# A change to a kernel

A Trainium2 kernel in raw Bass. Each change is traced through the code before it is run; then its result is given, and at the end why.

## The inputs

The reference program's inputs, by name, type and shape:

~~~text
x: float32 [3125, 128]
src: int32 [100000]
dst: int32 [100000]
edge_type_200: int32 [100000]
edge_weight1: float32 [100000, 1]
L0_gnn_V1: float32 [8, 128, 128]
L0_gnn_comp1: float32 [200, 8]
L0_gnn_loop1: float32 [128, 128]
L0_gnn_bias1: float32 [128]
L0_gnn_V2: float32 [8, 128, 128]
L0_gnn_comp2: float32 [200, 8]
L0_gnn_loop2: float32 [128, 128]
L0_gnn_bias2: float32 [128]
L1_gnn_W1: float32 [128, 128]
L1_gnn_b1: float32 [128]
L1_gnn_W2: float32 [128, 128]
L1_gnn_b2: float32 [128]
~~~

## The kernel

This version passes the check below. Parts that the changes do not touch are left out, as marked.

~~~python
from contextlib import ExitStack
import concourse.bass as bass
import numpy as np
from concourse import mybir
ALU = mybir.AluOpType
ACT = mybir.ActivationFunctionType
AX = mybir.AxisListType
F32, F16, BF16, I32 = mybir.dt.float32, mybir.dt.float16, mybir.dt.bfloat16, mybir.dt.int32
P = 128
N, D, E, R, NB = 3125, 128, 100000, 200, 8
GROUPS = -(-N // P)
LAST_ROWS = N - (GROUPS - 1) * P
# ... lines 13 to 57 left out
ET = 8
ET_CHUNKS = TILES // ET
RH = R // 2
# ... lines 61 to 63 left out
def after(eng, sem, value):
    if isinstance(value, int) and value <= 0:
        return
    eng.wait_ge(sem, value)
# ... lines 68 to 72 left out
    def __init__(self, eng, sem, base=0):
        self.eng, self.sem, self.at, self.count = eng, sem, base, 0
# ... lines 75 to 78 left out
def semaphore(nc, t, ctx, name):
    if t.second_branch and t.numbers:
        return ctx.enter_context(nc.semaphore(name, num=t.numbers.pop()))
    made = ctx.enter_context(nc.semaphore(name))
    if t.first_branch:
        t.numbers.append(made.num)
    return made
# ... lines 86 to 91 left out
def prepare(nc, io, t):
    x, src, dst, norm = io["x"], io["src"], io["dst"], io["edge_weight1"]
    with ExitStack() as ctx:
        sb = lambda n, s, d: ctx.enter_context(nc.sbuf_tensor("pre_" + n, s, d))
        sem = lambda n: ctx.enter_context(nc.semaphore("pre_" + n))
# ... lines 97 to 112 left out
        comp = sb("comp", [RH, 2, 2 * NB], F32)
        rest = sb("rest", [RH, 2, 2 * NB], F32)
# ... lines 115 to 118 left out
        pads_set, consts_set = sem("pads_set"), sem("consts_set")
# ... lines 120 to 137 left out
        def _(sp):
# ... lines 139 to 149 left out
            for l, name in enumerate(("L0_gnn_comp1", "L0_gnn_comp2")):
                for h in range(2):
                    sp.dma_start(comp[:, h, l * NB:(l + 1) * NB], io[name][h * RH:(h + 1) * RH, :]).then_inc(comp_in, 16)
# ... lines 153 to 167 left out
        def _(act):
# ... lines 169 to 171 left out
            def relu(c):
                act.wait_ge(scale_ready, c + 1)
                for g in range(c * XG, (c + 1) * XG):
                    ins = nc.scalar.activation(t.H[:, g, :], t.X[:, g, :], ACT.Relu, bias=shift[:, g:g + 1],
                                               scale=rstd[:, g:g + 1])
# ... lines 177 to 191 left out
        def _(pool):
# ... lines 193 to 197 left out
            g.memset(t.ident[:, :], 0.0).then_inc(consts_set, 1)
            g.memset(t.ones[:, :], 1.0).then_inc(consts_set, 1)
            g.memset(t.zero16[:, :], 0.0).then_inc(consts_set, 1)
            g.memset(t.ones16[:, :], 1.0).then_inc(consts_set, 1)
            g.memset(start[:, :], 0.0).then_inc(consts_set, 1)
            g.memset(half_lo[:, :], 0.0).then_inc(consts_set, 1)
            g.memset(wrong[:, :], 0.0).then_inc(consts_set, 1)
            g.memset(edges[:, :, :], 0.0).then_inc(consts_set, 1)
            pool.wait_ge(consts_set, 8)
            g.affine_select(out=t.ident[:, :], in_=t.ident[:, :], compare_op=ALU.not_equal, fill=1.0, base=0,
                            pattern=[[-1, P]], channel_multiplier=1).then_inc(consts_set, 1)
            pool.wait_ge(consts_set, 9)
            g.tensor_copy(t.ident16[:, :], t.ident[:, :]).then_inc(consts_set, 1)
            io_ = lambda out, pattern, base=0, cm=0: g.iota(out, pattern=pattern, base=base, channel_multiplier=cm,
                                                           allow_small_or_imprecise_dtypes=True).then_inc(consts_set, 1)
            io_(t.iota[:, :], [[1, KEYS]])
            io_(t.iota128[:, :], [[1, P]])
# ... lines 215 to 220 stand in the diff
            io_(copy_base[:, :, 1:CPG, 1], [[P, GROUPS], [0, CPG - 1]], base=-MARGIN + P)
            pool.wait_ge(dst_in, 48)
            g.tensor_copy(dst_f[:, :, :], raw_dst[:, :, :]).then_inc(dstf_ready, 1)
            pool.wait_ge(src_in, 48)
            g.tensor_copy(src_f[:, :, :], raw_src[:, :, :]).then_inc(srcf_ready, 1)
            pool.wait_ge(h_out, GROUPS // XG * 16)
            pool.wait_ge(idx_table_ready, 1)
            for i in range(FIRST_TILES):
                if i % CHUNK == 0 and i >= 2 * CHUNK:
                    pool.wait_ge(t.first_in[i // CHUNK % 2], i // CHUNK // 2 * CHUNK * 16)
                g.indirect_dma_start(t.ring[:, i, :], None, t.h1_dram,
                                     bass.IndirectOffsetOnAxis(ap=t.idx[:, i:i + 1], axis=0)).then_inc(t.first_in[i // CHUNK % 2], 16)
        @block.tensor
        def _(pe):
            m = nc.tensor
            def turn(blocks, ps_pair, done):
                for c in range(RAW):
# ... lines 238 to 243 left out
            pe.wait_ge(consts_set, 5)
# ... lines 245 to 252 left out
        def _(dve):
            v = nc.vector
            k = Chain(dve, ve)
            def finish_scale(c):
                cols = slice(c * XG, (c + 1) * XG)
                dve.wait_ge(sd_ready, c + 1)
                k.link(v.reciprocal(rstd[:, cols], rstd[:, cols]))
                v.scalar_tensor_tensor(out=shift[:, cols], in0=mv[:, cols, 0], scalar=-1.0, in1=rstd[:, cols],
                                       op0=ALU.mult, op1=ALU.mult).then_inc(scale_ready, 1)
            for c in range(GROUPS // XG):
                groups = range(c * XG, (c + 1) * XG)
                dve.wait_ge(x_in[c], 32 if c == GROUPS // XG - 1 else 16)
                for g in groups:
                    ins = v.bn_stats(stats[:, g, :], t.X[:, g, :])
                k.link(ins)
                for g in groups:
                    ins = v.bn_aggr(mv[:, g, :], stats[:, g, :])
                k.link(ins)
                v.tensor_scalar(rstd[:, c * XG:(c + 1) * XG], mv[:, c * XG:(c + 1) * XG, 1], EPS, None, ALU.add).then_inc(var_ready, 1)
                if c:
                    finish_scale(c - 1)
            finish_scale(GROUPS // XG - 1)
            dve.wait_ge(src_t, 1)
            v.tensor_copy(t.idx[:, 0:4 * P], ps_src[0][:, :])
# ... lines 277 to 283 stand in the diff
            dve.wait_ge(dst_t, 1)
            last = dst_f[:, RAW - 1, :]
            k.link(v.scalar_tensor_tensor(out=last, in0=last, scalar=float(PAD_DST - 1), in1=last, op0=ALU.is_lt, op1=ALU.mult))
            k.link(v.tensor_reduce(t_max[:, :], dst_f[:, :, :], AX.X, ALU.max))
            v.tensor_tensor(diag[1][:, :, :], t.ident[:, :].unsqueeze(1).to_broadcast(cols),
                            t_max[:, :].unsqueeze(2).to_broadcast(cols), ALU.mult).then_inc(high_ready, 1)
            k.link(v.tensor_single_scalar(ia[:, :], t.idx[:, :], 7, ALU.logical_shift_right))
            v.tensor_copy(fa[:, :], ia[:, :])
            dve.wait_ge(low_done, 1)
            v.tensor_copy(lowest[:, 0:4 * P], ps_low[0][:, :])
            k.link(v.tensor_copy(lowest[:, 4 * P:TILES], ps_low[1][:, 0:TILES - 4 * P]))
            by_chunk = lambda ap: ap.rearrange("p (c i) -> p c i", i=CHUNK)
            k.link(v.tensor_copy(start[:, 1:CHUNKS], by_chunk(lowest[:, :])[:, 1:CHUNKS, 0]))
            spread = lambda ap, parts: ap.unsqueeze(2).to_broadcast([parts, CHUNKS, CHUNK])
            by_half = lambda ap: ap.rearrange("p (h i) -> p h i", i=HALF)
            k.link(v.tensor_copy(half_lo[:, 1:HALVES], by_half(lowest[:, :])[:, 1:HALVES, 0]))
            k.link(v.scalar_tensor_tensor(out=by_half(n0[:, :]), in0=half_lo[:, 0:HALVES].unsqueeze(2).to_broadcast([P, HALVES, HALF]),
                                          scalar=float(HALF_MAX_AT), in1=by_half(lowest[:, :]), op0=ALU.add, op1=ALU.min))
# ... lines 302 to 305 left out
            v.scalar_tensor_tensor(out=t.key[:, :], in0=fa[:, :], scalar=float(TW), in1=t.rel[:, :], op0=ALU.mult, op1=ALU.add)
# ... lines 307 to 321 left out
            for i in reversed(range(HALF)):
                k.link(v.scalar_tensor_tensor(out=words_f[:, :, 0:2], in0=upper, scalar=float(1 << AT_BITS), in1=fours[:, :, :, i], op0=ALU.mult, op1=ALU.add))
                k.link(v.scalar_tensor_tensor(out=words_f[:, :, 2], in0=halves, scalar=float(1 << HALF_BITS), in1=half_at[:, :, i], op0=ALU.mult, op1=ALU.add))
# ... lines 325 to 351 left out
                                   op0=ALU.add, op1=ALU.is_gt)
            v.tensor_tensor(flags(f + 2, CHUNKS - 1), high_c[:, 0:CHUNKS - 1, CHUNK - 2], begin[:, 1:CHUNKS], ALU.is_ge)
            v.scalar_tensor_tensor(out=flags(f + 3, GROUPS - 1), in0=by_group[:, 0:GROUPS - 1, CPG - 1], scalar=float(-NODES),
                                   in1=nodes32[:, 0:GROUPS - 1, CPG - 1], op0=ALU.add, op1=ALU.is_gt)
            side = wrong[:, (f + 3) * CHUNKS + GROUPS:(f + 3) * CHUNKS + 2 * GROUPS]
            v.scalar_tensor_tensor(out=side, in0=by_group[:, :, 1], scalar=float(NODES), in1=nodes32[:, :, 1], op0=ALU.add, op1=ALU.is_lt)
            v.tensor_single_scalar(wrong[:, 2 * TILES + 4 * CHUNKS - 1:2 * TILES + 4 * CHUNKS], begin[:, CHUNKS - 1:CHUNKS],
                                   float(N - CN), ALU.is_lt)
            half_begin, high_h, n0_h = half_lo[0:1, :], by_half(high), by_half(n0_row)
            f += 4
            v.scalar_tensor_tensor(out=wrong[:, f * CHUNKS:f * CHUNKS + HALVES], in0=high_h[:, :, HALF - 1], scalar=float(1 - TW),
                                   in1=n0_h[:, :, HALF - 1], op0=ALU.add, op1=ALU.is_ge)
            v.scalar_tensor_tensor(out=flags(f + 2, HALVES - 1), in0=half_begin[:, 1:HALVES], scalar=float(-HN),
                                   in1=half_begin[:, 0:HALVES - 1], op0=ALU.add, op1=ALU.is_gt)
            v.tensor_tensor(wrong[:, (f + 4) * CHUNKS:(f + 4) * CHUNKS + CHUNKS - 1], high_c[:, 0:CHUNKS - 1, HALF - 2],
                            half_begin.rearrange("p (c h) -> p c h", h=2)[:, 0:CHUNKS - 1, 1], ALU.is_ge)
            k.link(v.tensor_single_scalar(wrong[:, (f + 5) * CHUNKS - 1:(f + 5) * CHUNKS], half_begin[:, HALVES - 1:HALVES],
                                          float(N - HN), ALU.is_lt))
# ... lines 370 to 375 stand in the diff
            k.link(v.tensor_tensor(rest[:, :, :], rest[:, :, :], t.comp[:, :, 1, :], ALU.subtract))
            k.link(v.tensor_copy(t.comp[:, :, 2, :], rest[:, :, :]))
class Coefficients:
    def __init__(self, nc, io, t, ctx, name):
        self.nc, self.io, self.t = nc, io, t
        sem = lambda n: semaphore(nc, t, ctx, f"{name}_{n}")
        self.etype = ctx.enter_context(nc.sbuf_tensor(f"{name}_types", [RH, 2, ET * P], BF16))
        self.onehot = ctx.enter_context(nc.sbuf_tensor(f"{name}_onehot", [RH, 2, 2, ET * P], BF16))
# ... lines 384 to 389 stand in the diff
        count = ET * P if not isinstance(m, int) else min(ET * P, E - m * ET * P)
        rows = self.t.types_dram.rearrange("(a n) -> a n", a=1)
        eng.dma_start(self.etype[:, s % 2, 0:count], rows[:, bass.ds(m * ET * P, count)].to_broadcast([RH, count]))\
           .then_inc(self.etype_in[s], 16)
    def make_onehot(self, eng, m, quarter_m, s):
        after(eng, self.product_done, m - 1)
        eng.wait_ge(self.etype_in[s], (quarter_m + 1) * 16)
        for h in range(2):
# ... lines 398 to 403 stand in the diff
        for e in range(ET):
            for h in range(2):
                ins = self.nc.tensor.matmul(self.ps[:, e * 6 * NB:(e + 1) * 6 * NB], self.onehot[:, s, h, e * P:(e + 1) * P],
                                            flat(self.t.comp[:, h, :, :]), start=(h == 0), stop=(h == 1))
        ins.then_inc(self.product_done, 1)
    def scale(self, eng, m, slot=None):
        eng.wait_ge(self.product_done, m + 1)
        self.nc.vector.tensor_reduce(self.summed[:, :, :], self.ps[:, 0:ET * 6 * NB].rearrange("p (e c n) -> p e n c", c=3, n=2 * NB),
                                     AX.X, ALU.add).then_inc(self.sum_ready, 1)
        eng.wait_ge(self.sum_ready, m + 1)
        for l in range(2):
            into = self.t.coef[l][:, bass.ds(m * ET if l or slot is None else slot * ET, ET), :]
            ins = self.nc.vector.tensor_tensor(into,
                                               self.summed[:, :, :].rearrange("p e (l b) -> p l e b", l=2)[:, l, :, :],
                                               self.t.norm[:, bass.ds(m * ET, ET)].unsqueeze(2).to_broadcast([P, ET, NB]), ALU.mult)
        ins.then_inc(self.coef_ready, 1)
class Finish:
    def __init__(self, nc, t, ctx, name, layer, whole=True):
        self.nc, self.t, self.layer, self.in_chunks = nc, t, layer, not whole
        sb = lambda n, s, d: ctx.enter_context(nc.sbuf_tensor(f"{name}_{n}", s, d))
        sem = lambda n: semaphore(nc, t, ctx, f"{name}_{n}")
# ... lines 425 to 456 left out
    def pe_turn(self, pe, g):
        after(pe, self.hT_ready, g)
        pe.wait_ge(self.staged, g + 1)
        self.nc.tensor.transpose(self.ps_h[:, 0:P], self.h_stage[:, :], self.t.ident[:, :]).then_inc(self.turned, 1)
    def pe_out(self, pe, g, ZT):
        t, m = self.t, self.nc.tensor
        if self.bank(g) is self.ps_o:
            after(pe, self.h_new if self.layer == 0 else self.parts_ready, g)
# ... lines 465 to 485 left out
    def act_relu(self, act, g, rows_dram):
        self.hold(act, self.out_done, g + 1)
        self.nc.scalar.activation(one(self.t.H, g), self.bank(g)[:, 0:P], ACT.Relu).then_inc(self.h_new, 1)
# ... lines 489 to 509 left out
    def dve_x(self, dve, g):
        t, v = self.t, self.nc.vector
        self.k = Chain(dve, self.chain, 8 * g)
        after(dve, self.xs_kept, g)
# ... lines 514 to 521 left out
    def dve_norm(self, dve, g):
# ... lines 523 to 525 left out
        v.tensor_scalar(t.dinv[:, bass.ds(g, 1)], self.roots[:, 1:2], 1.0, None, ALU.mult)
        k.link(v.tensor_scalar(self.r[:, :], self.xs[:, :], self.mv[:, 0:1], self.roots[:, 0:1], ALU.subtract, ALU.mult))
        v.tensor_scalar(self.hn[:, :], self.r[:, :], 0.0, None, ALU.max).then_inc(self.hn_ready, 1)
    def dve_parts(self, dve, g):
        t, v, k = self.t, self.nc.vector, Chain(dve, self.chain, 8 * g + 4)
        after(dve, self.parts_kept, g if self.in_chunks else 2 * g)
        dve.wait_ge(self.w1_done, g + 1)
        k.link(v.tensor_scalar(self.hp[:, :], self.bank(g)[:, P:2 * P], self.roots[:, 1:2], None, ALU.mult))
        split(v, k, self.hp, self.r, self.parts, self.parts_ready)
        assert self.k.count == 4 and k.count == 4
def split(v, k, whole, r, parts, done):
    k.link(v.tensor_scalar(parts[:, 0, :], whole[:, :], 1.0, None, ALU.mult))
    k.link(v.tensor_tensor(r[:, :], whole[:, :], parts[:, 0, :], ALU.subtract))
    k.link(v.tensor_scalar(parts[:, 1, :], r[:, :], 1.0, None, ALU.mult))
    v.tensor_tensor(parts[:, 2, :], r[:, :], parts[:, 1, :], ALU.subtract).then_inc(done, 1)
def relational_layer(nc, io, t, layer, rows_in, rows_out):
    name = f"rel{layer}"
    with ExitStack() as ctx:
        sb = lambda n, s, d: ctx.enter_context(nc.sbuf_tensor(f"{name}_{n}", s, d))
        sem = lambda n: semaphore(nc, t, ctx, f"{name}_{n}")
# ... lines 546 to 560 left out
        if layer == 0:
# ... lines 562 to 568 left out
            co = Coefficients(nc, io, t, ctx, name)
# ... lines 570 to 586 left out
        AHEAD = 6
# ... lines 588 to 606 left out
        def makes(g, j):
            return layer == 0 and not (isinstance(g, int) and g * CPG + j + AHEAD >= ET_CHUNKS)
# ... lines 609 to 635 left out
        def _(pool):
# ... lines 637 to 640 left out
            def half_way(c):
                at = c - LEAD
                if layer == 0:
                    hold(pool, co.product_done, at + (AHEAD + 1) if not (isinstance(c, int) and at + (AHEAD + 1) > ET_CHUNKS) else ET_CHUNKS)
# ... lines 645 to 664 left out
            def ahead_of(c, h):
                if layer == 0:
                    begun = {(5, 0): 1, (5, 1): 3, (6, 0): 5, (6, 1): 6, (7, 0): 7, (7, 1): 8}
                    hold(pool, co.product_done, begun.get((c, h), 0))
# ... lines 669 to 693 left out
        if layer == 0:
            @block.sync
            def _(sp):
                for m in range(AHEAD):
                    co.load(sp, m, m % 4)
                def load_sources(g, j):
                    k, s = number(g + 1, j), j // 2
                    after(sp, pick_ready, 2 * k - 2)
# ... lines 702 to 707 left out
                def group(g, parity):
                    for j in range(chunks_of(g)):
                        if makes(g, j):
                            co.load(sp, g * CPG + (j + AHEAD), (j + AHEAD) % 4)
# ... lines 712 to 720 left out
        else:
            @block.sync
            def _(sp):
                def load_sources(k, s):
                    after(sp, pick_ready, 2 * (k - (SOURCES - 1)))
# ... lines 726 to 748 left out
                        if isinstance(here, int) and 2 * QUADS - 4 < here < UNITS - 1:
                            load_early(here + 1, (here + 1) % 2)
                for k in range(SOURCES - 1):
                    load_sources(k, k)
                sp.wait_ge(roots_kept, 1)
                sp.dma_start(t.root_dram[:, :], roots_t).then_inc(roots_out, 16)
                sp.wait_ge(roots_out, 16)
                groups(sp, group)
                for q in range(2):
                    sp.wait_ge(early_done, UNITS - 1 + q + EARLY_BIAS)
                    s = (UNITS + q) % 2
                    sp.dma_start(t.early_slots[s][:, :, 0:LAST_BLOCKS, :].rearrange("p n b d -> p n (b d)"),
                                 t.A_dram[q * QUAD:(q + 1) * QUAD, :, PASSES * PASS * P:].rearrange("n p d -> p n d")).then_inc(t.last_in[q], 16)
        @block.vector
        def _(dve):
            v = nc.vector
            if layer == 0:
# ... lines 766 to 775 stand in the diff
                                nodes.unsqueeze(1).to_broadcast(shape), ALU.is_equal).then_inc(match_ready, 1)
            def build_lo(c, s):
                after(dve, m_free, c)
                shape = [P, CHUNK, P]
                v.tensor_tensor(lo[s][:, :, :], lows.unsqueeze(1).to_broadcast(shape),
                                t.src_lo[:, bass.ds(c * CHUNK, CHUNK)].unsqueeze(2).to_broadcast(shape), ALU.is_equal)
            def build_keys(c, s):
                shape = [P, CHUNK, KEYS]
                v.tensor_tensor(M[s][:, :, :], keys.unsqueeze(1).to_broadcast(shape),
                                t.key[:, bass.ds(c * CHUNK, CHUNK)].unsqueeze(2).to_broadcast(shape), ALU.is_equal).then_inc(m_ready, 1)
            def weigh(c, s, slot=0):
                after(dve, edges_done, c - 1)
                if layer == 0:
                    dve.wait_ge(co.coef_ready, c + 1)
                dve.wait_ge(match_ready, c + 1)
                shape = [P, CHUNK, NB, TW]
                first = slot * CHUNK if layer == 0 else c * CHUNK
                v.tensor_tensor(C[s][:, :, :, :], match[s].unsqueeze(2).to_broadcast(shape),
                                t.coef[layer][:, bass.ds(first, CHUNK), :].unsqueeze(3).to_broadcast(shape), ALU.mult).then_inc(c_ready, 1)
            def split_rows(k, pieces):
                for g0 in (piece * SPLIT_GROUPS for piece in pieces):
                    part = lambda i: h_parts[:, g0:g0 + SPLIT_GROUPS, i, :]
                    whole = t.H[:, g0:g0 + SPLIT_GROUPS, :]
                    k.link(v.tensor_scalar(part(0), whole, 1.0, None, ALU.mult))
                    k.link(v.tensor_tensor(h_rest, whole, part(0), ALU.subtract))
                    k.link(v.tensor_scalar(part(1), h_rest, 1.0, None, ALU.mult))
                    v.tensor_tensor(part(2), h_rest, part(1), ALU.subtract).then_inc(split_done, 1)
            split_chains = Chain(dve, split_chain)
            def make_pick(c, s, turn, halves=(0, 1)):
                for h in halves:
# ... lines 806 to 808 left out
                    after(dve, picked, 2 * c + (h - 1))
# ... lines 810 to 816 left out
            def keep_early(u):
# ... lines 818 to 821 left out
                if not isinstance(u, int) or u < QUADS:
                    dve.wait_ge(row_in, (u + 1) * 16)
                    v.scalar_tensor_tensor(out=into, in0=root_row[:, 0:cols], scalar=t.bias_col[:, 0:1], in1=ps_early[:, 0:cols],
                                           op0=ALU.mult, op1=ALU.add).then_inc(early_kept, 1)
# ... lines 826 to 828 left out
            def sum_degrees(q, parity):
                dve.wait_ge(a_kept, (q * CPG + (CPG + 1)) * 2 if not is_group(q, GROUPS - 1) else HALVES)
                after(dve, deg_done, q)
                v.tensor_reduce(deg_sum[:, :], A[parity][:, :, MARGIN:MARGIN + P].rearrange("p b n -> p n b"), AX.X, ALU.add).then_inc(deg_summed, 1)
            def fold_degrees(q, parity):
                dve.wait_ge(a_out, (q + 1) * 16)
                after(dve, deg_done, q)
                k = Chain(dve, deg_chain, 4 * q)
                blocks = lambda b0, b1: A[parity][:, b0:b1, MARGIN:MARGIN + P]
                for n in (12, 6, 3):
                    k.link(v.tensor_tensor(blocks(0, n), blocks(0, n), blocks(n, 2 * n), ALU.add))
                k.link(v.tensor_tensor(blocks(0, 2), blocks(0, 2), A[parity][:, 2:SRC_BLOCKS:SRC_BLOCKS - 3, MARGIN:MARGIN + P], ALU.add))
                v.tensor_tensor(deg_sum[:, :], A[parity][:, 0, MARGIN:MARGIN + P], A[parity][:, 1, MARGIN:MARGIN + P], ALU.add).then_inc(deg_summed, 1)
            def keep_deg(q):
                dve.wait_ge(deg_done, q + 1)
                v.tensor_scalar(t.deg[:, bass.ds(q, 1)], fin.ps_h[:, 2 * P:2 * P + 1], 1.0, None, ALU.mult).then_inc(deg_kept, 1)
            if layer == 1:
                dve.sem_inc(early_kept, EARLY_BIAS)
                v.tensor_scalar(roots, t.deg[:, :], 1.0, None, ALU.add).then_inc(plus_ready, 1)
                make_pick(0, 0, 0)
                split_rows(split_chains, range(GROUPS // SPLIT_GROUPS))
                match_nodes(0, 0)
                weigh(0, 0)
                keep_picked(0, 0, CHUNK - 1)
                make_pick(1, 1, 0)
            def group(g, parity):
# ... lines 855 to 862 stand in the diff
                        weigh(c, s, parity * CPG + j)
                        build_keys(c, s)
                        if is_first and j < 3:
                            split_rows(split_chains, ((0, 1), (2, 3), (4,))[j])
                        if j % 2 == 0:
                            behind = (g, 1) if j == 2 else (g - 1, 3)
                            if not (isinstance(g, int) and not first_picks(c - 1)):
                                keep_picked(number(*behind), 0, (parity * CPG + j - 1) % SLOTS_RING * CHUNK + CHUNK - 1)
                            if not (isinstance(g, int) and not first_picks(c + 1)):
                                make_pick(number(g, j + 1), j // 2, g - 1, (1,))
                        else:
                            ahead = (g, 3) if j == 1 else (g + 1, 1)
                            if not (isinstance(g, int) and not first_picks(c + 2)):
                                make_pick(number(*ahead), ahead[1] // 2, ahead[0] - 1, (0,))
                    if layer == 1 and j == 2 and not is_first:
                        fin.dve_x(dve, g - 1)
                    if layer == 1 and j == 3 and not is_first:
                        fin.dve_norm(dve, g - 1)
# ... lines 881 to 890 left out
                    if layer == 0 and not (isinstance(c, int) and c + AHEAD - 1 >= ET_CHUNKS):
                        co.scale(dve, c + (AHEAD - 1), (parity * CPG + j + AHEAD - 1) % COEF_RING)
                    if layer == 0 and j == 2 and not is_first:
                        fold_degrees(g - 1, 1 - parity)
                    if layer == 0 and j == 3 and not is_first:
# ... lines 896 to 920 left out
        def _(pe):
# ... lines 922 to 937 left out
            if layer == 0:
                for m in range(AHEAD):
                    co.multiply(pe, m, m % 2)
# ... lines 941 to 959 left out
            def sum_slab(c, s, at):
                keyed = lambda s, i: M[s][:, i, :].rearrange("p (a w) -> p a w", w=TW)
                half_at = (at[0:HALF], at[PE_ROW:PE_ROW + HALF])
                for h in range(2):
                    into = half_bank(ps_a[h])
                    after(pe, a_kept, 2 * c + (h - 1))
# ... lines 966 to 988 left out
            def next_bank(c, s):
                after(pe, zt_kept, c)
# ... lines 991 to 994 left out
            def degrees(q):
                pe.wait_ge(deg_summed, q + 1)
                after(pe, deg_kept, q)
                pe.wait_ge(fin.h_new, min(q + 2, GROUPS) if isinstance(q, int) and q >= GROUPS - 2 else q + 1)
                m_.matmul(fin.ps_h[:, 2 * P:2 * P + 1], deg_sum[:, :], t.ones[:, 0:1], start=True, stop=True).then_inc(deg_done, 1)
            def turn(g):
                if layer == 0:
                    after(pe, deg_kept, g - 1 if is_group(g, GROUPS - 1) else g)
# ... lines 1003 to 1005 left out
            def pick_rows(c, s):
                after(pe, row_ready, c - 1)
# ... lines 1008 to 1013 left out
            def pick_sixth(c, k, which):
                h = k % 2
                if which == 0:
                    if h == 0:
                        after(pe, row_ready, c)
# ... lines 1019 to 1024 left out
                    ins.then_inc(picked, 1)
            clear(ps_z[0], NB * CN)
            if layer == 1:
                pe.sem_inc(early_done, EARLY_BIAS)
                pe.wait_ge(root_ready, 1)
                m_.transpose(ps_early[0:GROUPS, 0:P], roots, t.ident[:, :]).then_inc(roots_turned, 1)
                pe.wait_ge(roots_kept, 1)
                pe.wait_ge(split_done, GROUPS // SPLIT_GROUPS)
                pick_rows(0, 0)
            def group(g, parity):
                is_first, is_last = is_group(g, 0), is_group(g, GROUPS - 1)
                for j in range(chunks_of(g) if layer == 0 or not is_last else 0):
                    c = g * CPG + j
                    if layer == 1 and is_group(g, GROUPS - 2) and j == 3:
                        for k, r in enumerate(ends):
                            load_words(r, CHUNKS - 2 + k)
                    at = positions(regs[j % 2]) if layer == 0 else None
                    if layer == 0 and j == 1 and not is_first and not is_last:
                        out(g - 1, 1 - parity)
                    if layer == 0:
                        sum_slab(c, j % 2, at)
                    picks_here = layer == 0 and not (isinstance(g, int) and not first_picks(c if j % 2 else c + 1))
                    nth = number(g, j // 2 * 2 + 1)
                    if picks_here:
                        if is_group(g, 1) and j == 0:
                            pe.wait_ge(split_done, GROUPS // SPLIT_GROUPS)
                        pick_sixth(nth, j, 0)
                    if makes(g, j):
                        co.multiply(pe, c + AHEAD, j % 2)
                    if picks_here:
                        pick_sixth(nth, j, 1)
                    if layer == 0 and not (isinstance(c, int) and c == CHUNKS - 1):
                        load_words(regs[1 - j % 2], c + 1)
                    if layer == 1 and not (isinstance(c, int) and c + 1 >= PICKED):
                        pick_rows(c + 1, 1 - j % 2)
                    if layer == 1:
                        load_words(regs[0], c)
                        at = positions(regs[0])
                    if layer == 1 and j == 0 and not (isinstance(g, int) and g < 2):
                        fin.pe_w1(pe, g - 2)
                    if layer == 0 and j == 3 and not is_first:
                        degrees(g - 1)
                    s, n = sum_edges(g, c, j, at)
                    first = (parity * CPG + j) * CHUNK
                    for i in range(n):
                        if layer == 1 and i == CHUNK - 1 and not (isinstance(c, int) and c >= PICKED):
                            pe.wait_ge(row_ready, c + 1)
                        if picks_here and i == HALF:
                            pick_sixth(nth, j, 2)
                        if layer == 0 and i == CHUNK - 1 and j % 2 == 1 and not (isinstance(c, int) and not first_picks(c)):
                            pe.wait_ge(row_ready, number(g, j) + 1)
                        ins = m_.matmul(bank(ps_z[s], NB)[:, :, bass.ds(at[i], TW)], ring[:, first + i, :], C[s][:, i, :, :],
                                        start=False, stop=(i == n - 1))
                    ins.then_inc(z_done, 1)
                    if not (isinstance(c, int) and c == CHUNKS - 1):
                        next_bank(c, s)
                        m_.matmul(bank(ps_z[1 - s], NB)[:, :, 0:1], ring[:, first + CHUNK - 1, :], C[s][:, CHUNK - 1, :, bass.ds(at[CHUNK], 1)],
                                  start=False, stop=False).then_inc(edges_done, 1)
                    if layer == 1 and j == 1 and not is_first and not is_last:
                        out(g - 1, 1 - parity)
                    if unit_of(g, j) is not None:
                        early(unit_of(g, j), unit_of(g, j) % 2 if isinstance(g, int) else parity)
                    if layer == 1 and j == 3 and not is_first:
# ... lines 1088 to 1093 left out
            if layer == 0:
                out(GROUPS - 1, (GROUPS - 1) % 2)
                degrees(GROUPS - 2)
                degrees(GROUPS - 1)
# ... lines 1098 to 1137 left out
        def _(act):
# ... lines 1139 to 1144 left out
                    copies.append((1 - parity, at[1]))
                if j == CPG - 1 and not is_group(g, GROUPS - 1):
                    copies.append((1 - parity, at[1]))
                return copies
            def spread_slab(g, j, parity, at, h):
                hold(act, a_kept, (g * CPG + j) * 2 + h)
                hold(act, a_done, (g * CPG + j) * 2 + (h + 1))
                if j == CPG - 1 and h == 0:
                    hold(act, deg_done, g)
                    hold(act, a_out, g * 16)
                for into, column in places(g, j, parity, at):
                    ins = s_.activation(A[into][:, :, bass.ds(column, HN)], half_bank(ps_a[h]), ACT.Copy)
                ins.then_inc(a_kept, 1)
            def spread(g, j, parity, at, s):
                hold(act, zt_kept, g * CPG + j)
                hold(act, z_done, g * CPG + (j + 1))
                if j == CPG - 1:
                    hold(act, fin.out_done, g)
# ... lines 1163 to 1168 stand in the diff
                act.wait_ge(roots_turned, 1)
                s_.activation(roots_t, ps_early[0:GROUPS, 0:P], ACT.Copy).then_inc(roots_kept, 1)
            def finish(q, rows):
                if layer == 0:
                    if is_group(q, 0):
                        hold(act, split_done, GROUPS // SPLIT_GROUPS)
                    fin.act_relu(act, q, rows_out)
                else:
                    fin.act_x(act, q)
            def group(g, parity):
                is_first, is_last = is_group(g, 0), is_group(g, GROUPS - 1)
                for j in range(chunks_of(g)):
                    c, s = g * CPG + j, j % 2
                    act.load(regs, t.copy_at[0:1, bass.ds(c, 1), :].rearrange("p a b -> p (a b)"))
                    if layer == 0:
                        act.load(half_regs, t.half_copy_at[0:1, bass.ds(c, 1), :].rearrange("p a b -> p (a b)"))
                    at = [act.snap(r, min_val=0, max_val=MARGIN + P) for r in regs + half_regs]
                    if layer == 0:
                        spread_slab(g, j, parity, at[2:4], 0)
# ... lines 1188 to 1193 stand in the diff
                    if j == 0 and is_first:
                        fin.act_stage(act, 0)
                    if j == layer + 1 and not is_first and not is_last:
                        finish(g - 1, rows_out)
                    if j == 2 and not is_first:
                        fin.act_stage(act, g)
                    if j == 3:
                        fin.act_hT(act, g)
                    if is_last and j == 0:
                        fin.act_stage(act, g)
                        if layer == 1:
                            fin.act_parts(act, g - 2)
                        finish(g - 1, rows_out)
                        fin.act_hT(act, g)
                    if is_last and j == 1 and layer == 1:
                        fin.act_hnT(act, g - 1)
                        fin.act_parts(act, g - 1)
# ... lines 1211 to 1217 left out
def dense_hidden(nc, t):
    name = "gcn0"
    with ExitStack() as ctx:
        sem = lambda n: semaphore(nc, t, ctx, f"{name}_{n}")
# ... lines 1222 to 1224 left out
        scale = ctx.enter_context(nc.sbuf_tensor(f"{name}_scale", [P, GROUPS], F32))
# ... lines 1226 to 1241 left out
        def _(pe):
            m = nc.tensor
            def sum_blocks(q):
                n, b0 = quad_slabs(q), PASSES * PASS
                pe.wait_ge(t.last_in[q], 16)
                after(pe, sum_ready, q - 1)
# ... lines 1248 to 1257 left out
            def weigh(q):
                pe.wait_ge(hidden_ready, q + 1)
                after(pe, hp_ready, q - 1)
# ... lines 1261 to 1279 left out
        def _(act):
            s_ = nc.scalar
            for q in range(QUADS + 1):
                if q < QUADS:
                    act.wait_ge(sum_ready, q + 1)
                    after(act, w_done, q - 1)
                    s_.activation(hidden[q % 2][:, 0:cols(q)], summed[q % 2][:, 0:cols(q)], ACT.Relu).then_inc(hidden_ready, 1)
# ... lines 1287 to 1292 left out
        def _(dve):
            v = nc.vector
            v.tensor_tensor(scale[:, :], t.dinv[:, :], t.dinv[:, :], ALU.mult).then_inc(scale_ready, 1)
            dve.wait_ge(scale_ready, 1)
            def add(q):
                dve.wait_ge(t_done, q + 1)
                after(dve, hidden_ready, q - 1)
# ... lines 1300 to 1304 left out
            def scaled(q):
                dve.wait_ge(w_done, q + 1)
                v.tensor_tensor(t.HP[1][:, own(q), :], by_slab(ps_o[q % 2], q),
                                scale[:, own(q)].unsqueeze(2).to_broadcast([P, quad_slabs(q), P]), ALU.mult).then_inc(hp_ready, 1)
            def remainder(q):
                after(dve, third_ready, q - 1)
# ... lines 1311 to 1320 left out
def dense_last(nc, t, out):
    name = "gcn1"
    with ExitStack() as ctx:
        sb = lambda n, s, d: ctx.enter_context(nc.sbuf_tensor(f"{name}_{n}", s, d))
        sem = lambda n: semaphore(nc, t, ctx, f"{name}_{n}")
# ... lines 1326 to 1340 left out
        def _(sp):
            def load(g, s, m):
                if isinstance(m, int) and m == 0:
                    return
                after(sp, agg_done, g - (SLOTS - 1))
# ... lines 1346 to 1348 left out
        def _(pe):
            def group(g, s, m):
                pe.wait_ge(t.a_in[s], (m + 1) * 16)
                after(pe, tail.z_ready, g - (SLOTS - 1))
# ... lines 1353 to 1364 left out
        def _(dve):
            v = nc.vector
            def group(g, s, m):
                dve.wait_ge(agg_done, g + 1)
                after(dve, z_out[s], m * 16)
# ... lines 1370 to 1373 left out
class DenseTail:
    def __init__(self, nc, t, ctx, name, last):
        self.nc, self.t, self.last = nc, t, last
        sem = lambda n: semaphore(nc, t, ctx, f"{name}_{n}")
        self.z_ready, self.passed = sem("z_ready"), sem("waits_passed")
        self.layer = 1 if last else 0
# ... lines 1380 to 1388 left out
    def scale_add(self, v, g, z, rest):
        return v.scalar_tensor_tensor(out=z[:, :], in0=z[:, :], scalar=self.t.dinv[:, bass.ds(g, 1)], in1=rest,
                                      op0=ALU.mult, op1=ALU.add)
# ... lines 1392 to 1394 left out
        ins = self.scale_add(v, g, z, t.bias_all[self.layer][:, :])
# ... lines 1396 to 1400 left out
    def pe_turn(self, pe, g, z):
        if isinstance(g, int) and g < 0:
            return
        after(pe, self.zT_ready, g)
# ... lines 1405 to 1415 left out
    def act(self, act, g, slot):
# ... lines 1417 to 1419 left out
        if exists(g - 2):
            hold(self.w_done, g - 1)
            s.activation(one(t.HP[1], g - 2), self.ps_o[:, 0:P], ACT.Copy, scale=t.dinv[:, bass.ds(g - 2, 1)]).then_inc(self.hp_kept, 1)
        if exists(g - 1):
            hold(self.w_done, g - 1)
            hold(self.turned, g)
            s.activation(self.zT[:, :], self.ps_t[:, 0:P], ACT.Relu).then_inc(self.zT_ready, 1)
# ... lines 1427 to 1430 left out
    def pe_multiply(self, pe, g):
# ... lines 1432 to 1434 left out
        after(pe, self.hp_kept, g)
        self.nc.tensor.matmul(self.ps_o[:, 0:P], self.zT[:, :], self.t.W[3][:, :], start=True, stop=True).then_inc(self.w_done, 1)
    def split_begin(self, dve, g, s):
        after(dve, self.parts_kept, g - (SLOTS - 1) + PARTS_BIAS)
        dve.wait_ge(self.hp_kept, g + 1)
        dve.sem_inc(self.passed, 1)
        self.nc.vector.tensor_scalar(self.parts[s][:, 0, :], one(self.t.HP[1], g), 1.0, None, ALU.mult).then_inc(self.chain, 1)
# ... lines 1442 to 1445 left out
    def split_second(self, dve, g, s):
        dve.wait_ge(self.chain, 3 * g + 2)
        self.nc.vector.tensor_scalar(self.parts[s][:, 1, :], self.r[:, :], 1.0, None, ALU.mult).then_inc(self.chain, 1)
# ... lines 1449 to 1451 left out
def any_order_coefficients(nc, io, t):
    with ExitStack() as ctx:
        co = Coefficients(nc, io, t, ctx, "any_coef")
# ... lines 1455 to 1464 left out
        def _(sp):
            chunks(sp, lambda m, quarter_m, s: co.load(sp, m, s))
        @block.tensor
        def _(pe):
            chunks(pe, lambda m, quarter_m, s: co.multiply(pe, m, s % 2))
        @block.vector
        def _(dve):
            def step(m, quarter_m, s):
                co.make_onehot(dve, m, quarter_m, s)
                co.scale(dve, m)
# ... lines 1475 to 1478 left out
        sb = lambda n, s, d: ctx.enter_context(nc.sbuf_tensor(f"{name}_{n}", s, d))
        sem = lambda n: semaphore(nc, t, ctx, f"{name}_{n}")
# ... lines 1481 to 1507 left out
def any_order_relational(nc, t, layer, rows_in, rows_out):
    name = f"any_rel{layer}"
    with ExitStack() as ctx:
# ... lines 1511 to 1557 left out
        def _(dve):
# ... lines 1559 to 1562 left out
            with dve.Fori(0, GROUPS) as g:
# ... lines 1564 to 1566 left out
                with dve.Fori(0, TILES) as tile:
# ... lines 1568 to 1570 left out
                    v.tensor_tensor(C[:, :, :], way.match[:, :].unsqueeze(1).to_broadcast(shape),
                                    t.coef[layer][:, bass.ds(tile, 1), :].rearrange("p a b -> p (a b)").unsqueeze(2).to_broadcast(shape),
                                    ALU.mult).then_inc(way.factor_ready, 1)
# ... lines 1574 to 1587 left out
def any_order_gcn(nc, t, layer, rows_in, rows_out, out):
    name = f"any_gcn{layer}"
    last = layer == 1
    with ExitStack() as ctx:
# ... lines 1592 to 1620 left out
        def _(act):
            def group(g):
                if last:
                    tail.store(act, g, z, out, stored)
                else:
                    tail.hold(act, tail.turned, g + 1)
                    nc.scalar.activation(tail.zT[:, :], tail.ps_t[:, 0:P], ACT.Relu).then_inc(tail.zT_ready, 1)
# ... lines 1628 to 1634 left out
        def _(dve):
            v = nc.vector
            def group(g):
# ... lines 1638 to 1649 left out
                else:
                    dve.wait_ge(tail.w_done, g + 1)
                    v.tensor_scalar(tail.hp[:, :], tail.ps_o[:, 0:P], t.dinv[:, bass.ds(g, 1)], None, ALU.mult)\
# ... lines 1653 to 1655 left out
class Tensors:
    pass
def program(nc, io, out, force_slow=False):
    t = Tensors()
    t.numbers, t.first_branch, t.second_branch = [], False, False
    with ExitStack() as ctx:
        sb = lambda n, s, d: ctx.enter_context(nc.sbuf_tensor(n, s, d))
        dram = lambda n, s, d: nc.dram_tensor(n, s, d, kind="Internal").ap()
        t.h1_dram, t.h2_dram = dram("h1_rows", (GROUPS * P, D), F32), dram("h2_rows", (GROUPS * P, D), F32)
        t.types_dram = dram("edge_types", (E,), BF16)
        t.A_dram = dram("A_slabs", (GROUPS, P, SRC_BLOCKS * P), F16)
        t.X, t.H = sb("X", [P, GROUPS, D], F32), sb("H", [P, GROUPS, D], F32)
        t.V = [sb(f"V{i}", [P, NB, D], F32) for i in range(2)]
        t.W = [sb(f"W{i}", [P, D], F32) for i in range(4)]
        t.bias_row = [sb(f"bias_row{i}", [1, D], F32) for i in range(2)]
        t.bias_all = [sb(f"bias_all{i}", [P, D], F32) for i in range(2)]
        t.ident, t.ones, t.ones16 = sb("ident", [P, P], F32), sb("ones", [P, P], F32), sb("ones16", [P, 2], F16)
        t.idx = sb("idx_table", [P, TILES], I32)
# ... lines 1674 to 1679 stand in the diff
        t.type_id = sb("type_id", [P, 2], F32)
        t.pe_row, t.copy_at = sb("pe_row", [1, CHUNKS, WORDS], I32), sb("copy_at", [1, CHUNKS + 2, 2], I32)
        t.slow = sb("slow", [1, 1], I32)
        t.deg, t.dinv = sb("deg", [P, GROUPS], F32), sb("dinv", [P, GROUPS], F32)
        t.ring = sb("ring", [P, RING, D], F32)
        t.first_in = [ctx.enter_context(nc.semaphore(n)) for n in ("ring_even", "ring_odd")]
        t.ident16, t.bias_col = sb("ident16", [P, P], BF16), sb("bias_col", [P, 1], F32)
        t.root_dram = dram("degree_roots", (GROUPS, P), F32)
        first_only = ExitStack()
        t.src_lo = first_only.enter_context(nc.sbuf_tensor("src_lo_table", [P, TILES], BF16, side="right"))
        t.key = first_only.enter_context(nc.sbuf_tensor("key_table", [P, TILES], BF16, side="right"))
        t.half_copy_at = first_only.enter_context(nc.sbuf_tensor("half_copy_at", [1, CHUNKS + 2, 4], I32, side="right"))
        prepare(nc, io, t)
        slow = nc.values_load(t.slow[0:1, 0:1], min_val=0, max_val=1)
        hp_rows = [dram(f"hp_rows{i}", (GROUPS * P, D), F32) for i in range(2)]
        right = lambda c, n, s, d: c.enter_context(nc.sbuf_tensor(n, s, d, side="right"))
        left = lambda c, n, s, d: c.enter_context(nc.sbuf_tensor(n, s, d))
        t.HP, t.S = [None, None], [None, None]
# ... lines 1698 to 1734 left out
def kernel(**inputs):
# ... lines 1736 to 1741 left out
    for name in _INS:
        a = _np.ascontiguousarray(inputs[name])
        arrays[f"in_{name}_dram"] = a
        io[name] = nc.dram_tensor(f"in_{name}_dram", a.shape, _mybir.dt.from_np(a.dtype), kind="ExternalInput").ap()
# ... lines 1746 to 1749 left out
~~~

## The check

Each version is built for the chip and then run in the instruction-level simulator with its race detector on. The run must end, and the outputs must be finite and agree with the reference within bounds. A version can fail by a data race, a semaphore race, a deadlock, NaN or inf, wrong values, a read of memory that it has not written, or a refusal by the build. The simulator fills memory that was never written with NaN and refuses most reads of bytes that still belong to an earlier tile.

## Change 1, to the kernel above

~~~diff
--- before.py
+++ after.py
@@ -215,6 +215,7 @@
             io_(t.node_id[:, :], [[P, SRC_BLOCKS]], cm=1)
             io_(t.type_id[:, :], [[RH, 2]], cm=1)
             io_(t.group_lo[:, :], [[P, GROUPS]])
+            g.memset(t.one_col[:, :], 1.0).then_inc(consts_set, 1)
             io_(nodes32[:, :, :], [[P, GROUPS], [NODES, CPG]])
             io_(copy_base[:, :, :, 0], [[P, GROUPS], [0, CPG]], base=-MARGIN)
             io_(copy_base[:, :, 0, 1], [[P, GROUPS]], base=-MARGIN - P)
@@ -277,7 +278,7 @@
             v.tensor_copy(t.idx[:, 4 * P:TILES], ps_src[1][:, 0:TILES - 4 * P]).then_inc(idx_table_ready, 1)
             dve.wait_ge(dstf_ready, 1)
             k.link(v.tensor_reduce(t_min[:, :], dst_f[:, :, :], AX.X, ALU.min))
-            dve.wait_ge(consts_set, 19)
+            dve.wait_ge(consts_set, 20)
             cols = [P, RAW, P]
             v.tensor_tensor(diag[0][:, :, :], t.ident[:, :].unsqueeze(1).to_broadcast(cols),
                             t_min[:, :].unsqueeze(2).to_broadcast(cols), ALU.mult).then_inc(low_ready, 1)
@@ -370,6 +371,7 @@
             k.link(v.tensor_reduce(bad[:, :], wrong[:, :], AX.X, ALU.add))
             k.link(v.tensor_scalar(t.slow[:, :], bad[0:1, 0:1], 0.0, None, ALU.is_gt))
             dve.wait_ge(comp_in, 64)
+            v.tensor_scalar(t.less_type[:, :], t.type_id[0:RH, :], -1.0, None, ALU.mult)
             k.link(v.tensor_copy(t.comp[:, :, 0, :], comp[:, :, :]))
             k.link(v.tensor_tensor(rest[:, :, :], comp[:, :, :], t.comp[:, :, 0, :], ALU.subtract))
             k.link(v.tensor_copy(t.comp[:, :, 1, :], rest[:, :, :]))
@@ -384,6 +386,7 @@
         self.ps = ctx.enter_context(nc.psum_tensor(f"{name}_ps", [P, 512], F32))
         self.etype_in = [sem(f"types_in{s}") for s in range(4)]
         self.summed, self.sum_ready = ctx.enter_context(nc.sbuf_tensor(f"{name}_summed", [P, ET, 2 * NB], F32)), sem("sum_ready")
+        self.squared = sem("squared")
         self.onehot_ready, self.product_done, self.coef_ready = sem("onehot_ready"), sem("product_done"), sem("coef_ready")
     def load(self, eng, m, s):
         after(eng, self.onehot_ready, m - 1)
@@ -398,6 +401,16 @@
             ins = self.nc.vector.tensor_scalar(self.onehot[:, s % 2, h, :], self.etype[:, s % 2, :], self.t.type_id[0:RH, h:h + 1],
                                                None, ALU.is_equal)
         ins.then_inc(self.onehot_ready, 1)
+    def square_and_turn(self, act, m, quarter_m, s, h):
+        if h == 0:
+            after(act, self.product_done, m - 1)
+            act.wait_ge(self.etype_in[s], (quarter_m + 1) * 16)
+        ins = self.onehot[:, s % 2, h, :]
+        self.nc.scalar.activation(ins, self.etype[:, s % 2, :], ACT.Square, bias=self.t.less_type[:, h:h + 1]).then_inc(self.squared, 1)
+        act.wait_ge(self.squared, 2 * m + (h + 1))
+        made = self.nc.scalar.activation(ins, ins, ACT.Relu, bias=self.t.one_col[:, 0:1], scale=-1.0)
+        if h == 1:
+            made.then_inc(self.onehot_ready, 1)
     def multiply(self, eng, m, s):
         after(eng, self.coef_ready, m)
         eng.wait_ge(self.onehot_ready, m + 1)
@@ -766,10 +779,8 @@
                 v.tensor_copy(node_ids, t.node_id[:, :]).then_inc(consts_ready, 1)
                 v.tensor_copy(keys, t.iota[:, :]).then_inc(consts_ready, 1)
                 dve.wait_ge(consts_ready, 2)
-                for m in range(AHEAD):
-                    co.make_onehot(dve, m, m // 4, m % 4)
-                    if m:
-                        co.scale(dve, m - 1, m - 1)
+                for m in range(AHEAD - 1):
+                    co.scale(dve, m, m)
             def match_nodes(c, s):
                 shape = [P, CHUNK, TW]
                 v.tensor_tensor(match[s], t.rel[:, bass.ds(c * CHUNK, CHUNK)].unsqueeze(2).to_broadcast(shape),
@@ -855,8 +866,6 @@
                 is_first, is_last = is_group(g, 0), is_group(g, GROUPS - 1)
                 for j in range(chunks_of(g) if layer == 0 or not is_last else 0):
                     c, s = g * CPG + j, j % 2
-                    if makes(g, j):
-                        co.make_onehot(dve, c + AHEAD, g + (j + AHEAD) // 4, (j + AHEAD) % 4)
                     if layer == 0:
                         match_nodes(c, s)
                         build_lo(c, s)
@@ -1163,6 +1172,9 @@
                 for into, column in places(g, j, parity, at):
                     ins = s_.activation(ZT[into][:, :, bass.ds(column, CN)], bank(ps_z[s], NB), ACT.Copy)
                 ins.then_inc(zt_kept, 1)
+            for m in range(AHEAD if layer == 0 else 0):
+                for h in range(2):
+                    co.square_and_turn(act, m, m // 4, m % 4, h)
             if layer == 1:
                 act.wait_ge(plus_ready, 1)
                 s_.activation(roots, roots, ACT.Sqrt).then_inc(root_ready, 1)
@@ -1188,6 +1200,8 @@
                         spread_slab(g, j, parity, at[4:6], 1)
                     if layer == 1 and j == 0 and not (isinstance(g, int) and g < 2):
                         fin.act_hnT(act, g - 2)
+                    for h in range(2 if makes(g, j) else 0):
+                        co.square_and_turn(act, c + AHEAD, g + (j + AHEAD) // 4, (j + AHEAD) % 4, h)
                     spread(g, j, parity, at, s)
                     if layer == 1 and j == 0 and not (isinstance(g, int) and (g < 2 or is_last)):
                         fin.act_parts(act, g - 2)
@@ -1674,6 +1688,7 @@
         t.dst, t.norm = sb("dst_table", [P, TILES], F32), sb("norm_table", [P, TILES], F32)
         t.rel = sb("rel_table", [P, TILES], F32)
         t.comp = sb("comp_parts", [RH, 2, 3, 2 * NB], BF16)
+        t.less_type, t.one_col = sb("less_type", [RH, 2], F32), sb("one_col", [RH, 1], F32)
         t.group_lo = sb("group_lo", [P, GROUPS], F32)
         t.iota, t.iota128, t.zero16 = sb("iota", [P, KEYS], F32), sb("iota128", [P, P], F16), sb("zero16", [P, 512], BF16)
         t.node_id = sb("node_id", [P, SRC_BLOCKS], F32)
~~~

### Trace

1. The diff, in order.
 - Pool memsets `t.one_col` to 1.0 with one more increment of `consts_set`.
 - The DVE wait on `consts_set` goes from 19 to 20.
 - DVE writes `t.less_type` from `t.type_id[0:RH, :]`.
 - `Coefficients` gains the semaphore `squared`.
 - New `square_and_turn` on ACT uses `etype`, `onehot`, `product_done`, `etype_in`, `squared` and `onehot_ready`.
 - The DVE preamble of layer 0 drops six `make_onehot` calls and keeps `AHEAD - 1` scales.
 - The DVE group loop drops `make_onehot(c + AHEAD)`.
 - The ACT preamble gains six `square_and_turn` pairs.
 - The ACT group loop gains the pair for `c + AHEAD`, after both `spread_slab` calls and before `spread`.
 - SBUF gains `less_type` [100, 2] and `one_col` [100, 1], both F32.

2. `consts_set` count. Eight memsets give 8, `affine_select` 9, `ident16` 10, `iota` 11, `iota128` 12. Then `node_id` 13, `type_id` 14, `group_lo` 15, the new memset 16, `nodes32` 17, and the three `copy_base` iotas 18, 19 and 20. The Pool waits at 8 and 9 and the PE wait at 5 come before the insertion in Pool order. The new constant 20 equals the total.

3. Are the two bias tables written before ACT reads them? `less_type` reads `type_id`, which DVE holds after its wait for 20. It is written in `prepare`, followed by linked DVE instructions. ACT reads it in a later block, after `slow = nc.values_load(...)`. `one_col` is covered by the same total of 20. Nothing reads either within `prepare`. Both are [100, 1] slices starting at partition 0, matching the 100 partitions of `etype`. Growth is 12 bytes of data per partition, so no space sum is needed.

4. Are the values the same? `type_id[p, h] = p + 100h`, and types lie in 0 to 199, exact in BF16. The square of (type − id) is 0 on a match and otherwise at least 1, and BF16 rounding does not take it below 1. Relu of 1 − square gives 1 or 0. The Trainium skill gives ACT as `func(scale * in + bias)`, with Square and Relu among its functions, so the one-hot is right.

5. Is the in-place pair ordered? Square increments `squared`, and `act.wait_ge(self.squared, 2 * m + (h + 1))` stands before Relu. For m = 0 the waits are 1 and 2; for m = 13 they are 27 and 28. Each equals the running total, so only the intended increment meets it. The h = 0 Relu has no increment of its own. The Trainium skill describes ACT's queue as strict FIFO, and the h = 1 Relu that raises `onehot_ready` is issued behind it. That remains a small question about completion, not a shown fault.

6. Is buffer reuse guarded? The `onehot` slot m % 2 waits for `product_done` ≥ m − 1, so multiply m − 2 is complete. `load(m)` waits for `onehot_ready` ≥ m − 1, so one-hot m − 2 is complete. Its two Squares, the readers of `etype`, were waited for through `squared`. The `etype_in[s]` increment for m + 4 needs one-hot m + 2, issued after ACT has passed its wait for m. These close.

7. Preamble, by hand. ACT makes one-hots 0 and 1 with no product wait, 2 after product 0, and so on to 5 after `product_done` ≥ 4. PE multiply m waits for `coef_ready` ≥ m and `onehot_ready` ≥ m + 1. DVE scales 0 to 4, so multiply 5 sees `coef_ready` 5. SP load 5 needs `onehot_ready` 4. Each wait is met by something earlier, so this part of the pipeline fills.

8. Steady loop, group 0, j = 0, c = 0. PE runs `sum_slab(0)` and then `co.multiply(pe, 6, 0)`, which waits for `onehot_ready` ≥ 7. ACT runs `spread_slab` for both halves, which need `a_done` 1 and 2 from `sum_slab(0)`, and then makes one-hot 6 after `product_done` ≥ 5. This is satisfiable. However, one-hot c + 6 now sits behind everything in ACT's `spread_slab(c)`, where it used to sit at the head of DVE's chunk. Does any hold there need a PE instruction issued after `multiply(c + 6)`?

9. The extra holds are `if j == CPG - 1 and h == 0: hold(act, deg_done, g)` and `hold(act, a_out, g * 16)`. In group 0 the first asks for 0, so nothing is required. In group 1, j = 3, c = 7, it asks for `deg_done` ≥ 1.

10. Who raises `deg_done` to 1? The increment is on the matmul in `degrees(q)`: `.then_inc(deg_done, 1)`. The in-loop call is `if layer == 0 and j == 3 and not is_first: degrees(g - 1)`. The calls after the loop are for `GROUPS - 2` and `GROUPS - 1`. Group 0 has no call, and group 1 calls `degrees(0)` only at j = 3.

11. PE order in group 1, j = 3: `sum_slab(7, ...)`, `pick_sixth(nth, j, 0)`, then `if makes(g, j): co.multiply(pe, c + AHEAD, j % 2)`, and only later `degrees(0)`. `makes(1, 3)` is true, since 7 + 6 = 13 is below `ET_CHUNKS` (98 for E = 100000 with 1024 edges per chunk). `multiply(13)` executes `eng.wait_ge(self.onehot_ready, 14)`.

12. Who raises `onehot_ready` to 14? In this branch only `square_and_turn(act, 13, ..., 1)` does, now that both DVE calls are gone. ACT issues it at c = 7 after `spread_slab(1, 3, ..., 0)`. By then six preamble one-hots and those for c = 0 to 6 give exactly 13. ACT waits for `deg_done` ≥ 1 before reaching the fourteenth.

13. The cycle is ACT hold on `deg_done` 1 → PE `degrees(0)` → PE wait on `onehot_ready` 14 → ACT `square_and_turn(13)` → the ACT hold. Could queue overlap break it? PE's wait stands ahead of `degrees(0)` in its own program. The Trainium skill lets TensorE pull only LDWEIGHTS forward, with matmuls kept in program order. ACT is strict FIFO. The body of `hold` is left out, but its calls carry semaphore and value as the waits do. DVE can still issue its share, yet it increments neither semaphore of the cycle.

14. Did the old order have this cycle? DVE made one-hot 13 first in chunk 7, before any wait on group 1's degrees, so PE passed `multiply(13)` and reached `degrees(0)`. The removed block was what kept the two apart.

15. Remaining places. `squared` comes through `semaphore(...)` in both uses of `Coefficients`, so the count grows by one on each branch. `any_order_coefficients` still calls `make_onehot`, and `squared` is unused there. In layer 1 `makes` is false and the preamble range is 0.

16. Weighing. No printed line shows a race, a bad operand or a wrong value before chunk 7. The wait cycle at group 1, j = 3 holds on every schedule. The forecast is that ACT and PE stop there for ever, with the other engines starving behind them.

Verdict before the run: it deadlocks (chance of passing: 3 in 100).

### Result

The version deadlocked.

~~~text
DeadlockException: Deadlock detected!
simulate(): machine quiescent with 43 timeline(s) still parked — deadlock:
  core 0 I-1105: parked on SemWait { wait: SyncWait { sync_type: semaphore, id: 176, ant_name: Some("rel0_onehot_ready"), wait_mode: sem_ge_imm, wait_value: Some(14), wait_reg: None }, receive_overhead_ns: 0 }
  core 0 I-1524: parked on SemWait { wait: SyncWait { sync_type: semaphore, id: 165, ant_name: Some("rel0_deg_done"), wait_mode: sem_ge_imm, wait_value: Some(1), wait_reg: None }, receive_overhead_ns: 7 }
  core 0 I-3830: parked on SemWait { wait: SyncWait { sync_type: semaphore, id: 176, ant_name: Some("rel0_onehot_ready"), wait_mode: sem_ge_imm, wait_value: Some(14), wait_reg: None }, receive_overhead_ns: 29 }
[cut]
~~~

## Trying a fix

Steps 11 to 13 found it. The parked `rel0_deg_done` 1 is ACT's hold; `rel0_onehot_ready` 14 fits PE's `multiply(13)` and also SP's `load(15)`, whose threshold is m - 1. One-hot 13 must precede the h = 0 hold, so its pair moves ahead of both slabs.

~~~diff
--- before.py
+++ after.py
@@ -1196,4 +1196,6 @@
                         act.load(half_regs, t.half_copy_at[0:1, bass.ds(c, 1), :].rearrange("p a b -> p (a b)"))
                     at = [act.snap(r, min_val=0, max_val=MARGIN + P) for r in regs + half_regs]
+                    for h in range(2 if makes(g, j) else 0):
+                        co.square_and_turn(act, c + AHEAD, g + (j + AHEAD) // 4, (j + AHEAD) % 4, h)
                     if layer == 0:
                         spread_slab(g, j, parity, at[2:4], 0)
@@ -1201,6 +1203,4 @@
                     if layer == 1 and j == 0 and not (isinstance(g, int) and g < 2):
                         fin.act_hnT(act, g - 2)
-                    for h in range(2 if makes(g, j) else 0):
-                        co.square_and_turn(act, c + AHEAD, g + (j + AHEAD) // 4, (j + AHEAD) % 4, h)
                     spread(g, j, parity, at, s)
                     if layer == 1 and j == 0 and not (isinstance(g, int) and (g < 2 or is_last)):
~~~

At c = 7, one-hot 13 needs only `product_done` 12 and its types, so ACT can raise `onehot_ready` to 14 before it holds for `deg_done`. PE then reaches `degrees(0)`. All counts and space stay unchanged. The new risk is that ACT waits for `load(c + 6)` before its slabs; the printed load heads SP's chunk, but left-out SP waits could need a later slab. A second fault may also lie past chunk 7. Chance of passing: 82 in 100.

The patched version passed the check.

The pass confirms the order: ACT raises one-hot 13 before its hold. "is ACT's hold" says more than the message, which names no engine: a parked `rel0_deg_done` 1 also fits DVE's `keep_deg(0)`. This cures the fault and keeps the change, with no run on a chip. ACT's slabs lose their place ahead of the one-hot. "must precede" is too strong: putting `degrees(g - 1)` ahead of PE's `co.multiply` would also break this cycle. "needs only" omits the waits on `squared`. The left-out SP waits caused no deadlock.

## Why change 1 failed

The rule follows from the order of each queue: a wait is never met if the increment that meets it stands, directly or through other queues, behind a wait for work queued after the first wait. Before the change, DVE made the one-hot at the head of its chunk, outside ACT's queue. Each queue keeps its waits in order on a chip as well, so a chip would be expected to hang too (not run).

The trace in hindsight. The forecast before the first run was right, and steps 9 to 13 decided it.

Step 14 is loosely worded in "before any wait on group 1's degrees": the hold in group 1 waits on group 0's degrees, which `degrees(0)` raises. Its conclusion stands.

Step 13 rested on the left-out body of `hold`. The parked line alone does not settle that it blocks, since it also fits `keep_deg(0)`; the pass after moving the one-hot ahead of the hold bears it out. Step 3 relied on unprinted block boundaries, and step 5 left open the completion of the first Relu, which has no increment of its own. The patched version keeps both forms, so the check accepts them; on a chip, not run. The recount of `consts_set` to 20 holds. The trace named no second fault, and the run of the patched version showed none.

To carry over. When work that raises a semaphore moves to another engine's queue, list the waits ahead of it there, and check that the instructions raising them do not stand, directly or through further queues, behind a wait on the moved work's result.
